# A change to a kernel

A Trainium2 kernel in Tile for eight cores. Each change is traced through the code before it is run; then its result is given, and at the end why.

## The inputs

From the reference program:

~~~python
kernel_name = 'mk_rec_standalone_d1_rec_r8_3d0e9f'
_drawn_inputs = setup_float32
def setup_float32(seed: int=0):
    np.random.seed(seed)
    _w = jnp.asarray
    def _rec_inputs():
        import jax
        import jax.numpy as jnp
        _rk = jax.random.key(0)
        r_inputs = -0.000520686 + 1.00062 * jax.random.normal(jax.random.fold_in(_rk, 1), (512, 256), jnp.float32)
        return r_inputs
    r_inputs = _rec_inputs()
    def _L0_rec_setup():
        import jax, jax.numpy as jnp
        import numpy as np
        NUM_FIELDS = 32
        EMBED_DIM = 64
        CIN_UNITS = [128, 128, 128]
        BATCH = 1024
        key = jax.random.key(0)
        ks = jax.random.split(key, 9)
        inputs = jax.random.normal(ks[0], (BATCH, NUM_FIELDS * EMBED_DIM), dtype=jnp.float32)
        W1 = jax.random.normal(ks[1], (CIN_UNITS[0], NUM_FIELDS * NUM_FIELDS), dtype=jnp.float32) * 0.02
        b1 = jax.random.normal(ks[2], (CIN_UNITS[0],), dtype=jnp.float32) * 0.02
        W2 = jax.random.normal(ks[3], (CIN_UNITS[1], NUM_FIELDS * CIN_UNITS[0]), dtype=jnp.float32) * 0.02
        b2 = jax.random.normal(ks[4], (CIN_UNITS[1],), dtype=jnp.float32) * 0.02
        W3 = jax.random.normal(ks[5], (CIN_UNITS[2], NUM_FIELDS * CIN_UNITS[1]), dtype=jnp.float32) * 0.02
        b3 = jax.random.normal(ks[6], (CIN_UNITS[2],), dtype=jnp.float32) * 0.02
        fc_W = jax.random.normal(ks[7], (1, sum(CIN_UNITS)), dtype=jnp.float32) * 0.02
        fc_b = jax.random.normal(ks[8], (1,), dtype=jnp.float32) * 0.02
        return {'inputs': inputs, 'W1': W1, 'b1': b1, 'W2': W2, 'b2': b2, 'W3': W3, 'b3': b3, 'fc_W': fc_W, 'fc_b': fc_b}
    _L0_rec_all = _L0_rec_setup()
    _L0_rec_in = {k: v for k, v in _L0_rec_all.items() if k in ('W1', 'b1', 'W2', 'b2', 'W3', 'b3', 'fc_W', 'fc_b')}
    del _L0_rec_all
    return {'r_inputs': r_inputs, 'L0_rec_W1': _L0_rec_in['W1'], 'L0_rec_b1': _L0_rec_in['b1'], 'L0_rec_W2': _L0_rec_in['W2'], 'L0_rec_b2': _L0_rec_in['b2'], 'L0_rec_W3': _L0_rec_in['W3'], 'L0_rec_b3': _L0_rec_in['b3'], 'L0_rec_fc_W': _L0_rec_in['fc_W'], 'L0_rec_fc_b': _L0_rec_in['fc_b']}
def setup_float32(seed=0):
    import zlib
    import numpy as np
    out = dict(_drawn_inputs(seed))
    spreads = {}
    factors = {}
    for name, (base, spread) in spreads.items():
        noise = np.random.default_rng([zlib.crc32(name.encode()), seed]).standard_normal(out[name].shape)
        drawn = base * np.exp(spread * noise) if base else spread * noise
        out[name] = jnp.asarray(drawn.astype(out[name].dtype))
    for name, factor in factors.items():
        out[name] = (out[name] * factor).astype(out[name].dtype)
    return out
def setup_inputs():
    return {k: jnp.asarray(v).astype(jnp.bfloat16) for k, v in setup_float32(0).items()}
~~~

## The kernel

This version passes the check below.

~~~python
import struct
from concourse import mybir
BF = mybir.dt.bfloat16
F32 = mybir.dt.float32
ALU = mybir.AluOpType
ACTF = mybir.ActivationFunctionType
ENG = mybir.EngineType
GROUPS = [list(range(8))]
ONE_PAIR = struct.unpack("f", struct.pack("I", 0x3F803F80))[0]
def input_shard_spec():
    m = ("core_a", "core_b", "hbm")
    return {
        "r_inputs": (m, None),
        "L0_rec_W1": (None, m),
        "L0_rec_W2": (None, m),
        "L0_rec_W3": (None, m),
    }
def kernel(tc, ins, outs):
    nc = tc.nc
    x, w1, w2, w3 = (ins[k] for k in ("r_inputs", "L0_rec_W1", "L0_rec_W2", "L0_rec_W3"))
    fcw, fcb = ins["L0_rec_fc_W"], ins["L0_rec_fc_b"]
    b1, b2, b3 = ins["L0_rec_b1"], ins["L0_rec_b2"], ins["L0_rec_b3"]
    with (
        tc.sbuf_pool(name="sb", bufs=1) as sb,
        tc.psum_pool(name="psA", bufs=4) as psA,
        tc.psum_pool(name="ps", bufs=1) as ps,
        nc.allow_non_contiguous_dma(reason="small vectors"),
        tc.manual_schedule(engines={ENG.PE, ENG.DVE, ENG.Activation, ENG.SP, ENG.Pool}),
    ):
        w3s = sb.tile([128, 4, 128], BF, name="w3s")
        w2s = sb.tile([128, 4, 128], BF, name="w2s")
        w1s = sb.tile([128, 128], BF, name="w1s")
        B = sb.tile([128, 512], BF, name="B")
        ones = sb.tile([128, 128], BF, name="ones")
        idn_t = sb.tile([128, 128], BF, name="idn_t")
        E = sb.tile([128, 6, 4, 32], BF, name="E")
        ad = [sb.tile([128, 512], BF, name=f"a{t}") for t in (6, 7)]
        fcc = sb.tile([128, 3], BF, name="fcc")
        b1b = sb.tile([128, 128], BF, name="b1b")
        b2c = sb.tile([128, 1], BF, name="b2c")
        b3c = sb.tile([128, 1], BF, name="b3c")
        X0e = sb.tile([128, 512], BF, name="X0e")
        LB = sb.tile([128, 129], BF, name="LB")
        dm = sb.tile([128, 512], BF, name="dm")
        x1 = sb.tile([128, 4, 129], F32, name="x1")
        sel = sb.tile([128, 2], F32, name="sel")
        v3m = sb.tile([128, 4], BF, name="v3m")
        v3t = sb.tile([128, 8, 4], BF, name="v3t")
        w1m = sb.tile([128, 128], BF, name="w1m")
        w1t = sb.tile([128, 8, 128], BF, name="w1t")
        cm = sb.tile([128, 256], BF, name="cm")
        C = sb.tile([128, 8, 128], BF, name="C")
        fcbb = sb.tile([2, 1], BF, name="fcbb")
        fcbf = sb.tile([2, 1], F32, name="fcbf")
        ym = sb.tile([2, 4], BF, name="ym")
        ya = sb.tile([2, 8, 4], BF, name="ya")
        ysum = sb.tile([128, 4], F32, name="ysum")
        junk = sb.tile([128, 4, 129], BF, name="junk")
        idn = idn_t[:]
        xv = x.rearrange("(b h4) (hh d) -> (h4 hh) b d", b=8, hh=4)
        nc.gpsimd.dma_start(out=fcc[:], in_=fcw.rearrange("a (j p) -> p (a j)", p=128))
        nc.sync.dma_start(out=X0e[0:32, :].rearrange("p (b d) -> p b d", b=8), in_=xv)
        nc.sync.dma_start(out=w3s[:].rearrange("p a b -> p (a b)"), in_=w3[:, :])
        nc.sync.dma_start(out=w1s[:], in_=w1[:, :])
        nc.sync.dma_start(out=w2s[:].rearrange("p a b -> p (a b)"), in_=w2[:, :])
        nc.vector.memset(ones[:].bitcast(F32), ONE_PAIR)
        nc.gpsimd.affine_select(out=idn, in_=ones[:], pattern=[[-1, 128]], compare_op=ALU.is_equal,
                                fill=0.0, base=0, channel_multiplier=1)
        nc.gpsimd.dma_start(out=b2c[:], in_=b2.rearrange("(p a) -> p a", a=1))
        nc.gpsimd.dma_start(out=b3c[:], in_=b3.rearrange("(p a) -> p a", a=1))
        nc.vector.memset(dm[:], 0.0)
        nc.scalar.activation(junk[0:1, 0, 0:1], dm[0:1, 0:1], ACTF.Copy)
        nc.vector.memset(LB[:], 0.0)
        nc.sync.dma_start(out=b1b[:], in_=b1.rearrange("(a p) -> a p", a=1).to_broadcast([128, 128]))
        for t, a in ((6, ad[0]), (7, ad[1])):
            nc.sync.dma_start(out=a[:], in_=X0e[4 * t:4 * t + 4, :].unsqueeze(1).to_broadcast([4, 32, 512]))
            if t == 6:
                nc.sync.dma_start(out=LB[32:33, 0:128], in_=fcw[0:1, 0:128])
                nc.sync.dma_start(out=fcbb[:], in_=fcb.rearrange("(p a) -> p a", a=1).to_broadcast([2, 1]))
        nc.vector.memset(x1[:, :, 128:129], 1.0)
        nc.vector.memset(sel[:], 0.0)
        nc.vector.memset(sel[0:64, 0:1], 1.0)
        nc.vector.memset(sel[64:128, 1:2], 1.0)
        nc.vector.memset(X0e[32:64, :].bitcast(F32), ONE_PAIR)
        nc.vector.memset(X0e[64:128, :].bitcast(F32), ONE_PAIR)
        nc.vector.tensor_copy(E[:, 0:4].rearrange("p t h g -> p (t h) g"),
                              idn[:, 0:16].unsqueeze(2).to_broadcast([128, 16, 32]))
        nc.scalar.activation(E[:, 4:6].rearrange("p t h g -> p (t h) g"),
                             idn[:, 16:24].unsqueeze(2).to_broadcast([128, 8, 32]), ACTF.Copy)
        x1ps = ps.tile([128, 4, 128], F32, name="x1ps")
        misc = ps.tile([128, 64], F32, name="misc")
        cps = ps.tile([128, 256], F32, name="cps")
        wps = ps.tile([128, 128], BF, name="w")
        def warm(n, cols=512):
            for _ in range(n):
                nc.tensor.matmul(x1ps[:].rearrange("p a b -> p (a b)")[:, 0:cols], dm[:, 0:128], dm[:, 0:cols],
                                 start=True, stop=True)
        with tc.collective(replica_groups=GROUPS, sems=5,
                           shared_outs=[v3t[:], w1t[:], C[:], LB[0:32, 0:128], ya[:]]) as cc:
            sv, sw, sc, sl, sy = cc.sems
            XX = [sb.tile([128, 512], BF, name=f"xx{t}") for t in range(8)]
            def rep(t):
                A = psA.tile([128, 512], F32, name="A")
                nc.tensor.matmul(A[:], E[:, t].rearrange("p a b -> p (a b)"), X0e[:], start=True, stop=True)
                return A
            def copy_a(t, A):
                a = sb.tile([128, 512], BF, name=f"a{t}")
                nc.scalar.activation(a[:], A[:], ACTF.Copy)
                return a
            def square(t, a, eng=None):
                (eng or nc.vector).tensor_mul(XX[t][:], a[:], B[:])
            warm(3)
            nc.tensor.matmul(x1ps[:].rearrange("p a b -> p (a b)"), dm[:, 0:128], dm[:], start=True, stop=False)
            A0 = rep(0)
            A1 = rep(1)
            nc.vector.tensor_copy(B[0:32, :], X0e[0:32, :])
            nc.scalar.activation(B[64:96, :], X0e[0:32, :], ACTF.Copy)
            nc.vector.tensor_copy(B[32:64, :], X0e[0:32, :])
            nc.vector.tensor_copy(B[96:128, :], X0e[0:32, :])
            for i in range(4):
                nc.tensor.matmul(misc[:, i:i + 1], w3s[:, i, :], fcc[:, 2:3], start=True, stop=True)
            nc.scalar.activation(v3m[:], misc[:, 0:4], ACTF.Copy)
            iv = cc.remote_dma_broadcast_einops(v3t[:], v3m[:], remote_sem=sv, repeat="R p f -> S p R f")
            cc.wait_inc(sv, iv, acquire=[v3t[:]])
            V3 = v3t[:].rearrange("p r f -> p (r f)")
            nc.tensor.transpose(wps[:], w1s[:], idn)
            nc.scalar.activation(w1m[:], wps[:], ACTF.Copy)
            iw = cc.remote_dma_broadcast_einops(w1t[:], w1m[:], remote_sem=sw, repeat="R p f -> S p R f")
            cc.wait_inc(sw, iw, acquire=[w1t[:]])
            square(0, A0)
            A2 = rep(2)
            A3 = rep(3)
            square(1, A1)
            a2 = copy_a(2, A2)
            a3 = copy_a(3, A3)
            square(2, a2)
            A4 = rep(4)
            for i in range(4):
                nc.tensor.matmul(cps[32 * i:32 * i + 32, 0:128], V3, w2s[:, i, :], start=True, stop=True,
                                 tile_position=(0, 32 * i))
            for i in range(4):
                nc.tensor.matmul(cps[32 * i:32 * i + 32, 128:256], fcc[:, 1:2].to_broadcast([128, 32]), w2s[:, i, :],
                                 start=True, stop=True, tile_position=(0, 32 * i))
            nc.tensor.matmul(misc[0:32, 8:9], V3, b2c[:], start=True, stop=True)
            nc.tensor.matmul(misc[32:33, 8:9], fcc[:, 1:2], b2c[:], start=True, stop=False)
            nc.tensor.matmul(misc[32:33, 8:9], fcc[:, 2:3], b3c[:], start=False, stop=True)
            nc.scalar.activation(cm[:], cps[:], ACTF.Copy)
            ic = cc.remote_dma_broadcast_einops(C[:], cm[:, 0:128], remote_sem=sc, repeat="R p f -> S p R f")
            cc.wait_inc(sc, ic, acquire=[C[:]])
            il = cc.remote_dma_broadcast_einops(LB[0:32, 0:128], cm[0:128:32, 128:256], remote_sem=sl,
                                                repeat="R h m -> S (R h) m")
            cc.wait_inc(sl, il, acquire=[LB[0:32, 0:128]])
            A5 = rep(5)
            nc.gpsimd.tensor_mul(XX[6][:], ad[0][:], B[:])
            square(4, A4)
            a5 = copy_a(5, A5)
            square(3, a3)
            square(5, a5)
            square(7, ad[1])
            nc.scalar.activation(LB[0:33, 128:129], misc[0:33, 8:9], ACTF.Copy)
            blk = [slice(128 * k, 128 * k + 128) for k in range(4)]
            for t in (0, 1, 2, 4, 3, 5, 7, 6):
                for k in range(4):
                    nc.tensor.matmul(x1ps[:, k], XX[t][:, blk[k]], w1t[:, t], start=False, stop=t == 6 and k == 3)
            nc.vector.tensor_add(x1[:, :, 0:128], x1ps[:], b1b[:].unsqueeze(1).to_broadcast([128, 4, 128]))
            dps = [psA.tile([128, 129], F32, name="A") for _ in range(4)]
            for k in range(4):
                nc.tensor.matmul(dps[k][:], X0e[:, blk[k]], LB[:, 0:129], start=True, stop=False)
                for t in range(8):
                    nc.tensor.matmul(dps[k][:, 0:128], XX[t][:, blk[k]], C[:, t], start=False, stop=t == 7)
                nc.vector.scalar_tensor_tensor(junk[:, k], dps[k][:], 1.0, x1[:, k], ALU.mult, ALU.mult,
                                               accum_out=ysum[:, k:k + 1])
            nc.vector.tensor_copy(fcbf[:], fcbb[:])
            nc.tensor.matmul(misc[0:2, 32:36], sel[:], ysum[:], start=True, stop=True)
            nc.vector.tensor_scalar(ym[:], misc[0:2, 32:36], fcbf[:], None, ALU.add)
            iy = cc.remote_dma_broadcast_einops(ya[:], ym[:], remote_sem=sy, repeat="R p f -> S p R f")
            cc.wait_inc(sy, iy, acquire=[ya[:]])
        nc.sync.dma_start(out=outs[0].rearrange("(r k i) a -> i (r k a)", r=8, k=4),
                          in_=ya[:].rearrange("p r k -> p (r k)"))
~~~

## The check

Each version is built for the chip and then run in the instruction-level simulator with its race detector on. The run must end, and the outputs must be finite and agree with the reference within bounds. A version can fail by a data race, a semaphore race, a deadlock, NaN or inf, wrong values, a read of memory that it has not written, or a refusal by the build. The simulator fills memory that was never written with NaN and refuses most reads of bytes that still belong to an earlier tile. Tile gives a tile its slot at its first write; tiles of one tag take their slots in the order in which the code first writes them, while other ready work may be reordered; a deadlock over slots is found when the kernel is built.

## Change 1, to the kernel above

~~~diff
--- before.py
+++ after.py
@@ -22,9 +22,10 @@
     b1, b2, b3 = ins["L0_rec_b1"], ins["L0_rec_b2"], ins["L0_rec_b3"]
     with (
         tc.sbuf_pool(name="sb", bufs=1) as sb,
-        tc.psum_pool(name="psA", bufs=4) as psA,
+        tc.psum_pool(name="psA", bufs=5) as psA,
         tc.psum_pool(name="ps", bufs=1) as ps,
         nc.allow_non_contiguous_dma(reason="small vectors"),
+        nc.allow_low_precision(reason="the last sum rounds to the output's type"),
         tc.manual_schedule(engines={ENG.PE, ENG.DVE, ENG.Activation, ENG.SP, ENG.Pool}),
     ):
         w3s = sb.tile([128, 4, 128], BF, name="w3s")
@@ -33,7 +34,12 @@
         B = sb.tile([128, 512], BF, name="B")
         ones = sb.tile([128, 128], BF, name="ones")
         idn_t = sb.tile([128, 128], BF, name="idn_t")
-        E = sb.tile([128, 6, 4, 32], BF, name="E")
+        E = sb.tile([128, 2, 4, 32], BF, name="E")
+        EW = sb.tile([128, 4, 32], BF, name="EW")
+        X0p = sb.tile([128, 512], BF, name="X0p")
+        yb = sb.tile([128, 4, 32], F32, name="yb")
+        yt0 = sb.tile([128, 65], F32, name="yt0")
+        yt1 = sb.tile([128, 2, 33], F32, name="yt1")
         ad = [sb.tile([128, 512], BF, name=f"a{t}") for t in (6, 7)]
         fcc = sb.tile([128, 3], BF, name="fcc")
         b1b = sb.tile([128, 128], BF, name="b1b")
@@ -43,18 +49,15 @@
         LB = sb.tile([128, 129], BF, name="LB")
         dm = sb.tile([128, 512], BF, name="dm")
         x1 = sb.tile([128, 4, 129], F32, name="x1")
-        sel = sb.tile([128, 2], F32, name="sel")
         v3m = sb.tile([128, 4], BF, name="v3m")
         v3t = sb.tile([128, 8, 4], BF, name="v3t")
         w1m = sb.tile([128, 128], BF, name="w1m")
         w1t = sb.tile([128, 8, 128], BF, name="w1t")
         cm = sb.tile([128, 256], BF, name="cm")
         C = sb.tile([128, 8, 128], BF, name="C")
-        fcbb = sb.tile([2, 1], BF, name="fcbb")
-        fcbf = sb.tile([2, 1], F32, name="fcbf")
-        ym = sb.tile([2, 4], BF, name="ym")
-        ya = sb.tile([2, 8, 4], BF, name="ya")
-        ysum = sb.tile([128, 4], F32, name="ysum")
+        fcbb = sb.tile([128, 1], BF, name="fcbb")
+        ym = sb.tile([128, 2], BF, name="ym")
+        ya = sb.tile([4, 8, 2], BF, name="ya")
         junk = sb.tile([128, 4, 129], BF, name="junk")
         idn = idn_t[:]
         xv = x.rearrange("(b h4) (hh d) -> (h4 hh) b d", b=8, hh=4)
@@ -66,6 +69,7 @@
         nc.vector.memset(ones[:].bitcast(F32), ONE_PAIR)
         nc.gpsimd.affine_select(out=idn, in_=ones[:], pattern=[[-1, 128]], compare_op=ALU.is_equal,
                                 fill=0.0, base=0, channel_multiplier=1)
+        nc.gpsimd.memset(X0p[:].bitcast(F32), ONE_PAIR)
         nc.gpsimd.dma_start(out=b2c[:], in_=b2.rearrange("(p a) -> p a", a=1))
         nc.gpsimd.dma_start(out=b3c[:], in_=b3.rearrange("(p a) -> p a", a=1))
         nc.vector.memset(dm[:], 0.0)
@@ -73,24 +77,27 @@
         nc.vector.memset(LB[:], 0.0)
         nc.sync.dma_start(out=b1b[:], in_=b1.rearrange("(a p) -> a p", a=1).to_broadcast([128, 128]))
         for t, a in ((6, ad[0]), (7, ad[1])):
-            nc.sync.dma_start(out=a[:], in_=X0e[4 * t:4 * t + 4, :].unsqueeze(1).to_broadcast([4, 32, 512]))
+            nc.sync.dma_start(out=a[:], in_=B[4 * t:4 * t + 4, :].unsqueeze(1).to_broadcast([4, 32, 512]))
             if t == 6:
                 nc.sync.dma_start(out=LB[32:33, 0:128], in_=fcw[0:1, 0:128])
-                nc.sync.dma_start(out=fcbb[:], in_=fcb.rearrange("(p a) -> p a", a=1).to_broadcast([2, 1]))
+                nc.sync.dma_start(out=fcbb[:], in_=fcb.rearrange("(p a) -> p a", a=1).to_broadcast([128, 1]))
         nc.vector.memset(x1[:, :, 128:129], 1.0)
-        nc.vector.memset(sel[:], 0.0)
-        nc.vector.memset(sel[0:64, 0:1], 1.0)
-        nc.vector.memset(sel[64:128, 1:2], 1.0)
+        nc.vector.memset(yb[:], 0.0)
         nc.vector.memset(X0e[32:64, :].bitcast(F32), ONE_PAIR)
         nc.vector.memset(X0e[64:128, :].bitcast(F32), ONE_PAIR)
-        nc.vector.tensor_copy(E[:, 0:4].rearrange("p t h g -> p (t h) g"),
-                              idn[:, 0:16].unsqueeze(2).to_broadcast([128, 16, 32]))
-        nc.scalar.activation(E[:, 4:6].rearrange("p t h g -> p (t h) g"),
-                             idn[:, 16:24].unsqueeze(2).to_broadcast([128, 8, 32]), ACTF.Copy)
+        nc.vector.tensor_copy(E[:].rearrange("p t h g -> p (t h) g"),
+                              idn[:, 0:8].unsqueeze(2).to_broadcast([128, 8, 32]))
+        for t in range(2, 6):
+            r = 32 * (t % 4)
+            src = idn_t[r:r + 32, r + 4 * t:r + 4 * t + 4].unsqueeze(2).to_broadcast([32, 4, 32])
+            if t < 4:
+                nc.vector.tensor_copy(EW[r:r + 32], src)
+            else:
+                nc.scalar.activation(EW[r:r + 32], src, ACTF.Copy)
         x1ps = ps.tile([128, 4, 128], F32, name="x1ps")
         misc = ps.tile([128, 64], F32, name="misc")
-        cps = ps.tile([128, 256], F32, name="cps")
-        wps = ps.tile([128, 128], BF, name="w")
+        cw = ps.tile([128, 320], F32, name="cw")
+        cps, wps = cw[:, 0:256], cw[:, 256:320].bitcast(BF)
         def warm(n, cols=512):
             for _ in range(n):
                 nc.tensor.matmul(x1ps[:].rearrange("p a b -> p (a b)")[:, 0:cols], dm[:, 0:128], dm[:, 0:cols],
@@ -99,42 +106,51 @@
                            shared_outs=[v3t[:], w1t[:], C[:], LB[0:32, 0:128], ya[:]]) as cc:
             sv, sw, sc, sl, sy = cc.sems
             XX = [sb.tile([128, 512], BF, name=f"xx{t}") for t in range(8)]
+            x0n = X0e[:].rearrange("p (b u d) -> p u b d", b=8, u=2)
             def rep(t):
                 A = psA.tile([128, 512], F32, name="A")
-                nc.tensor.matmul(A[:], E[:, t].rearrange("p a b -> p (a b)"), X0e[:], start=True, stop=True)
+                nc.tensor.matmul(A[:], E[:, t].rearrange("p a b -> p (a b)"), x0n, start=True, stop=True)
                 return A
+            def rep32(t):
+                r = 32 * (t % 4)
+                A = psA.tile([128, 512], F32, name="A")
+                nc.tensor.matmul(A[:], EW[r:r + 32].rearrange("p a b -> p (a b)"), B[r:r + 32, :], start=True, stop=True)
+                return A
+            def permuted(out):
+                return out.rearrange("p (u b d) -> p u b d", b=8, u=2)
             def copy_a(t, A):
                 a = sb.tile([128, 512], BF, name=f"a{t}")
                 nc.scalar.activation(a[:], A[:], ACTF.Copy)
                 return a
             def square(t, a, eng=None):
                 (eng or nc.vector).tensor_mul(XX[t][:], a[:], B[:])
-            warm(3)
+            warm(2, 128)
+            warm(2)
             nc.tensor.matmul(x1ps[:].rearrange("p a b -> p (a b)"), dm[:, 0:128], dm[:], start=True, stop=False)
             A0 = rep(0)
             A1 = rep(1)
-            nc.vector.tensor_copy(B[0:32, :], X0e[0:32, :])
-            nc.scalar.activation(B[64:96, :], X0e[0:32, :], ACTF.Copy)
-            nc.vector.tensor_copy(B[32:64, :], X0e[0:32, :])
-            nc.vector.tensor_copy(B[96:128, :], X0e[0:32, :])
+            nc.vector.tensor_copy(permuted(B[0:32, :]), x0n[0:32])
+            nc.scalar.activation(permuted(B[64:96, :]), x0n[0:32], ACTF.Copy)
+            nc.vector.tensor_copy(permuted(B[32:64, :]), x0n[0:32])
+            nc.vector.tensor_copy(permuted(B[96:128, :]), x0n[0:32])
             for i in range(4):
                 nc.tensor.matmul(misc[:, i:i + 1], w3s[:, i, :], fcc[:, 2:3], start=True, stop=True)
             nc.scalar.activation(v3m[:], misc[:, 0:4], ACTF.Copy)
             iv = cc.remote_dma_broadcast_einops(v3t[:], v3m[:], remote_sem=sv, repeat="R p f -> S p R f")
             cc.wait_inc(sv, iv, acquire=[v3t[:]])
             V3 = v3t[:].rearrange("p r f -> p (r f)")
-            nc.tensor.transpose(wps[:], w1s[:], idn)
-            nc.scalar.activation(w1m[:], wps[:], ACTF.Copy)
+            nc.tensor.transpose(wps, w1s[:], idn)
+            nc.scalar.activation(w1m[:], wps, ACTF.Copy)
             iw = cc.remote_dma_broadcast_einops(w1t[:], w1m[:], remote_sem=sw, repeat="R p f -> S p R f")
             cc.wait_inc(sw, iw, acquire=[w1t[:]])
             square(0, A0)
-            A2 = rep(2)
-            A3 = rep(3)
+            A2, A3, A4, A5 = rep32(2), rep32(3), rep32(4), rep32(5)
             square(1, A1)
             a2 = copy_a(2, A2)
-            a3 = copy_a(3, A3)
+            square(3, A3)
             square(2, a2)
-            A4 = rep(4)
+            a4 = copy_a(4, A4)
+            nc.gpsimd.tensor_copy(X0p[0:32, :], B[0:32, :])
             for i in range(4):
                 nc.tensor.matmul(cps[32 * i:32 * i + 32, 0:128], V3, w2s[:, i, :], start=True, stop=True,
                                  tile_position=(0, 32 * i))
@@ -144,36 +160,46 @@
             nc.tensor.matmul(misc[0:32, 8:9], V3, b2c[:], start=True, stop=True)
             nc.tensor.matmul(misc[32:33, 8:9], fcc[:, 1:2], b2c[:], start=True, stop=False)
             nc.tensor.matmul(misc[32:33, 8:9], fcc[:, 2:3], b3c[:], start=False, stop=True)
-            nc.scalar.activation(cm[:], cps[:], ACTF.Copy)
+            nc.scalar.activation(cm[:], cps, ACTF.Copy)
             ic = cc.remote_dma_broadcast_einops(C[:], cm[:, 0:128], remote_sem=sc, repeat="R p f -> S p R f")
             cc.wait_inc(sc, ic, acquire=[C[:]])
             il = cc.remote_dma_broadcast_einops(LB[0:32, 0:128], cm[0:128:32, 128:256], remote_sem=sl,
                                                 repeat="R h m -> S (R h) m")
             cc.wait_inc(sl, il, acquire=[LB[0:32, 0:128]])
-            A5 = rep(5)
-            nc.gpsimd.tensor_mul(XX[6][:], ad[0][:], B[:])
-            square(4, A4)
             a5 = copy_a(5, A5)
-            square(3, a3)
+            square(6, ad[0])
+            square(4, a4)
             square(5, a5)
             square(7, ad[1])
             nc.scalar.activation(LB[0:33, 128:129], misc[0:33, 8:9], ACTF.Copy)
             blk = [slice(128 * k, 128 * k + 128) for k in range(4)]
-            for t in (0, 1, 2, 4, 3, 5, 7, 6):
+            for t in (0, 1, 3, 2, 6, 4, 5, 7):
                 for k in range(4):
-                    nc.tensor.matmul(x1ps[:, k], XX[t][:, blk[k]], w1t[:, t], start=False, stop=t == 6 and k == 3)
+                    nc.tensor.matmul(x1ps[:, k], XX[t][:, blk[k]], w1t[:, t], start=False, stop=t == 7 and k == 3)
             nc.vector.tensor_add(x1[:, :, 0:128], x1ps[:], b1b[:].unsqueeze(1).to_broadcast([128, 4, 128]))
             dps = [psA.tile([128, 129], F32, name="A") for _ in range(4)]
             for k in range(4):
-                nc.tensor.matmul(dps[k][:], X0e[:, blk[k]], LB[:, 0:129], start=True, stop=False)
+                nc.tensor.matmul(dps[k][:], X0p[:, blk[k]], LB[:, 0:129], start=True, stop=False)
                 for t in range(8):
                     nc.tensor.matmul(dps[k][:, 0:128], XX[t][:, blk[k]], C[:, t], start=False, stop=t == 7)
+                dh, bg = divmod(k, 2)
+                c = 2 * bg + dh
                 nc.vector.scalar_tensor_tensor(junk[:, k], dps[k][:], 1.0, x1[:, k], ALU.mult, ALU.mult,
-                                               accum_out=ysum[:, k:k + 1])
-            nc.vector.tensor_copy(fcbf[:], fcbb[:])
-            nc.tensor.matmul(misc[0:2, 32:36], sel[:], ysum[:], start=True, stop=True)
-            nc.vector.tensor_scalar(ym[:], misc[0:2, 32:36], fcbf[:], None, ALU.add)
-            iy = cc.remote_dma_broadcast_einops(ya[:], ym[:], remote_sem=sy, repeat="R p f -> S p R f")
+                                               accum_out=yb[:, c, 0:1])
+                if bg == 0:
+                    nc.vector.transpose(yt0[:, 32 * dh:32 * dh + 32], yb[:, c])
+                else:
+                    nc.vector.transpose(yt1[:, dh, 0:32], yb[:, c])
+                if k == 0:
+                    nc.vector.tensor_copy(yt0[:, 64:65], fcbb[:])
+                    nc.vector.tensor_copy(yt1[:, 0, 32:33], fcbb[:])
+                elif k == 1:
+                    nc.vector.reduce_sum(yt1[:, 1, 32:33], yt1[:, 0], axis=mybir.AxisListType.X)
+                elif k == 2:
+                    nc.vector.reduce_sum(ym[:, 0:1], yt0[:], axis=mybir.AxisListType.X)
+                else:
+                    nc.vector.reduce_sum(ym[:, 1:2], yt1[:, 1], axis=mybir.AxisListType.X)
+            iy = cc.remote_dma_broadcast_einops(ya[:], ym[0:128:32, :], remote_sem=sy, repeat="R p f -> S p R f")
             cc.wait_inc(sy, iy, acquire=[ya[:]])
-        nc.sync.dma_start(out=outs[0].rearrange("(r k i) a -> i (r k a)", r=8, k=4),
+        nc.sync.dma_start(out=outs[0].rearrange("(q g) a -> g (q a)", g=4),
                           in_=ya[:].rearrange("p r k -> p (r k)"))
~~~

### Trace

1. The diff, in order.
   - Pool `psA` goes from 4 to 5 buffers, and `allow_low_precision` is added.
   - `E` shrinks to two groups. New tiles are `EW`, `X0p`, `yb`, `yt0` and `yt1`.
   - `sel`, `fcbf` and `ysum` go. `fcbb` becomes [128,1], `ym` [128,2] and `ya` [4,8,2].
   - A Pool memset of `X0p` is added.
   - The two loads of `ad` now take their source from `B` instead of `X0e`, and the `fcbb` load widens to 128 partitions.
   - The `sel` memsets become one `yb` memset. The selectors become `E` for t=0,1 and `EW` for t=2..5.
   - `cps` and `w` merge into `cw`, with `wps` as a bitcast view.
   - `rep` reads the permuted view `x0n`, `rep32` is new, and the `B` copies permute columns.
   - Squares and the matmul order over t are rearranged, and `X0p[0:32]` is copied from `B`.
   - The tail becomes DVE transposes and reductions, and the output view changes.

2. PSUM banks. `psA` takes 5 banks, and `x1ps`, `misc` and `cw` one each, so 8 of 8. `cw` is 320 * 4 = 1280 bytes, inside a 2 KiB bank. `wps` covers 64 fp32 words, which is 128 bf16 at unit step, so each pair fills an aligned word. The transpose clears the bank's written bits, and every `cps` matmul has `start=True`, so nothing in that bank accumulates across the clear.

3. Slots of tag `A`. The first writes are A0, A1, A2, A3, A4, A5, then d0 to d3. A5 is the sixth and needs a free slot of the five, such as A0's, which is released by `square(0, A0)`. That line stands before `rep32(5)` on DVE and needs `B` and A0 only. d0 follows `square(1, A1)`, d1 follows `copy_a(2, A2)`, d2 follows `square(3, A3)` and d3 follows `copy_a(4, A4)`. None of these needs a later PE instruction, so no cycle appears from the count.

4. `EW` by hand. For t=2, r=64: rows 64..95 of the identity, columns 72..75, so the selected rows are 72..75, which in `B` hold fields 8..11. For t=3, r=96 and the columns are 108..111, fields 12..15. For t=4, r=0, columns 16..19. For t=5, r=32, columns 52..55, fields 20..23. Four quadrants of one tile are written and read separately, and each A has a bank of its own while it is live, so different row tiles do not share one at the same time.

5. The `ad` loads. Are the bytes of `B` there when they are read? The line is now `nc.sync.dma_start(out=a[:], in_=B[4 * t:4 * t + 4, :].unsqueeze(1).to_broadcast([4, 32, 512]))`. For t=6 it reads `B[24:28, :]`, and for t=7 `B[28:32, :]`, all 512 columns. It is traced before `x1ps` is declared and before the collective is opened.

6. Writers of `B`, searched from the top. `B = sb.tile([128, 512], BF, name="B")` only names it. The DMAs before the loop fill `fcc`, `X0e`, `w3s`, `w1s`, `w2s`, `b2c`, `b3c` and `b1b`. The memsets before it fill `ones`, `X0p`, `dm` and `LB`, and `affine_select` fills `idn_t`. No line writes `B`. The first writer of rows 0..31 is `nc.vector.tensor_copy(permuted(B[0:32, :]), x0n[0:32])`, inside the collective, after `A1 = rep(1)`.

7. Can the scheduler move the loads behind that copy? Dependences follow the order in which accesses are traced, so the earlier read and later write form a write-after-read: the copy must wait for the DMA, not the reverse. `manual_schedule` also covers SP. In the old code the source was `X0e[24:28]` and `X0e[28:32]`, which the first SP DMA had loaded. That producer edge is lost with the source change, and no new one replaces it. The read therefore meets bytes that were never written under the name `B`, on every schedule.

8. What follows from it. Memory that was never written holds NaN, and `ad[0]` and `ad[1]` would carry it into XX[6] and XX[7], then `x1ps` and the result. The refused read itself comes first. A tile also gets its slot at its first write, so the two loads name a tile with no slot yet; that could surface at the build, but the cause is the same read before a write.

9. The remaining places, briefly. Columns of `B` are ordered (u b d) with u of 2, b of 8 and d of 32. Block k therefore has u = k // 2 and b = 4 * (k % 2) + g, where g is the 32-partition quadrant. `divmod(k, 2)` gives dh = u and bg = k % 2, matching. `X0p` takes the same permuted rows from `B`, with ones elsewhere from the Pool memset.

10. The tail. `yb` is zeroed, and column 0 of group c receives the accumulator, c = 0, 2, 1, 3 for k = 0..3. The 32x32 block transpose puts each quadrant's 32 sums in its first row. The Trainium skill's Vector page says the DVE transpose works on 32×32 blocks only, which is all that is needed here.

11. The sums. `yt0` has 64 sums plus the bias in column 64, all written before the reduction at k=2. `yt1[:, 0]` has 32 sums plus the bias, reduced at k=1 into `yt1[:, 1, 32:33]`, and k=3 reduces 33 columns of `yt1[:, 1]`. Each bias counts once. `ym[0:128:32, :]` gives 4 partitions by 2, and output index r * 8 + bg * 4 + g agrees with `(q g)`, q = 2r + bg. The bf16 result of the reductions falls under the added low-precision permission.

12. Weighing. The arithmetic of the permutation and the tail holds, and the bank and slot counts fit. The loads of `ad` from `B`, placed ahead of every write to `B`, are a certain fault and the earliest met. NaN in the output would be its later consequence, and a stop over the missing slot at the build its less likely form. The forecast is a refused read of memory not yet written.

Verdict before the run: it reads memory that it has not written, or goes out of bounds (chance of passing: 4 in 100).

### Result

The version read memory that it had not written, or went out of bounds.

~~~text
concourse.bass_interp.WorkerFailure: Worker process crashed during simulation: 1 (exit code 1), 2 (exit code 1), 3 (exit code 1), 4 (exit code 1), 5 (exit code 1), 6 (exit code 1), 7 (exit code 1), 8 (exit code 1)
Worker 1 raised RuntimeError: Attempt to read data for sbuf tensor B_108 (id: 9) accessed memory that's uninitialized
(The other workers' errors are in this exception's `raised`, and on stderr.)
~~~

## Trying a fix

Steps 5 to 7 found this fault: `B_108` in the message is `B`, whose rows 24 to 31 the two `ad` loads read before the first write. A repair must trace the copy into `B[0:32, :]` ahead of them; moving it keeps the permuted source.

~~~diff
--- before.py
+++ after.py
@@ -77,4 +77,6 @@
         nc.vector.memset(LB[:], 0.0)
         nc.sync.dma_start(out=b1b[:], in_=b1.rearrange("(a p) -> a p", a=1).to_broadcast([128, 128]))
+        nc.vector.tensor_copy(B[0:32, :].rearrange("p (u b d) -> p u b d", b=8, u=2),
+                              X0e[0:32, :].rearrange("p (b u d) -> p u b d", b=8, u=2))
         for t, a in ((6, ad[0]), (7, ad[1])):
             nc.sync.dma_start(out=a[:], in_=B[4 * t:4 * t + 4, :].unsqueeze(1).to_broadcast([4, 32, 512]))
@@ -130,5 +132,4 @@
             A0 = rep(0)
             A1 = rep(1)
-            nc.vector.tensor_copy(permuted(B[0:32, :]), x0n[0:32])
             nc.scalar.activation(permuted(B[64:96, :]), x0n[0:32], ACTF.Copy)
             nc.vector.tensor_copy(permuted(B[32:64, :]), x0n[0:32])
~~~

The copy needs only the load of `X0e` rows 0 to 31, issued earlier on SP, so the `ad` loads gain a writer without a cycle between DVE and SP. The same two views keep the column order (u b d) for every square. No tile or bank is added. What remains is a fault that the refused read hid, in the row-tiled `rep32` or the tail; the indices worked through by hand agree. Chance of passing: 86 in 100.

The patched version passed the check.

The run confirms that the refused read is gone, and with it that the build, the row-tiled `rep32` and the tail hold under the simulator; the patched version was not run on a chip. The patch cures the fault and keeps the source `B`. The DVE memsets of `x1`, `yb` and `X0e`, and the `E` copy, now stand in manual order behind a copy that waits for the `X0e` load. The two edits ran together.

## Why change 1 failed

Tile draws its dependences from the order in which accesses are traced, so a later write waits for an earlier read and never feeds it. In the kernel before the change, the same loads were safe because an earlier SP DMA had filled `X0e[0:32]`. That a read of never-written memory stops the run comes from the check and the message.

A chip's result would likely be wrong too (inferred, not run): `square(6, ad[0])` and `square(7, ad[1])` would carry whatever bytes SBUF held into the sums.

The trace in hindsight. The forecast before the run was right. Steps 5 to 7 decided it: the source rows, the search for a writer, and the traced order.

The failing run settles step 8's doubt: the build went through, and the read failed in the simulator. The patched version, which passed, supports the bank, slot, permutation and tail findings of steps 2 to 4 and 9 to 11.

To carry over. When a load is re-pointed from one buffer to another, find the writers of the bytes that the load now reads, and confirm that in traced order they stand before the load.
